# A change to a kernel

A Trainium2 kernel in raw Bass. Each change is traced through the code before it is run; then its result is given, and at the end why.

## The inputs

From the reference program:

~~~python
kernel_name = 'mk_macaron_d2_jaxref_r4_19f759'
~~~

The reference program's inputs, by name, type and shape:

~~~text
L0_attn_hidden_states: float32 [2, 2048, 256]
L0_attn_Wq: float32 [256, 256]
L0_attn_bq: float32 [256]
L0_attn_Wk: float32 [256, 256]
L0_attn_bk: float32 [256]
L0_attn_Wv: float32 [256, 256]
L0_attn_bv: float32 [256]
L0_attn_W1: float32 [256, 256]
L0_attn_b1: float32 [256]
L0_attn_W2: float32 [256, 16]
L0_attn_b2: float32 [16]
L0_ffn_wg: float32 [256, 8]
L0_ffn_W: float32 [8, 256, 256]
L0_ffn_b: float32 [8, 256]
L1_attn_W_in: float32 [256, 256]
L1_attn_b_in: float32 [256]
L1_attn_W_out: float32 [256, 256]
L1_attn_b_out: float32 [256]
L1_attn_decay: float32 []
L1_attn_mix: float32 []
L1_ffn_Wg: float32 [256, 8]
L1_ffn_bg: float32 [8]
L1_ffn_W1: float32 [8, 256, 256]
L1_ffn_b1: float32 [8, 256]
L1_ffn_W2: float32 [8, 256, 256]
L1_ffn_b2: float32 [8, 256]
~~~

## The kernel

This version passes the check below. Parts that the changes do not touch are left out, as marked.

~~~python
from contextlib import ExitStack
import numpy as np
import concourse.bass as bass
from concourse import mybir
ALU = mybir.AluOpType
ACT = mybir.ActivationFunctionType
AX_X = mybir.AxisListType.X
F32 = mybir.dt.float32
BF16 = mybir.dt.bfloat16
I32 = mybir.dt.int32
P = 128
B, S = 2, 2048
D = 256
KD = D // P
T = B * S
NT = T // P
TB = S // P
E = 8
# ... lines 19 to 24 stand in the diff
LN_EPS = 1e-5
STD_EPS = 1e-6
NORM_MIN = 1e-4
PHASES = ("moe0", "attn", "moe0", "moe1", "mixer", "moe1")
# ... lines 29 to 34 stand in the diff
    def __init__(self, eng, sem):
        self.eng, self.sem, self.n, self.seen = eng, sem, 0, {}
    def wait(self, *ticks):
        for tick in ticks:
            if tick is None:
                continue
            if isinstance(tick, list):
                self.wait(*tick)
                continue
            sem, value = tick
            if self.seen.get(sem.name, 0) < value:
                self.eng.wait_ge(sem, value)
                self.seen[sem.name] = value
    def done(self, instruction):
        instruction.then_inc(self.sem, 1)
        self.n += 1
        return (self.sem, self.n)
    def last(self):
        return (self.sem, self.n) if self.n else None
class Transfers:
    def __init__(self, queue, sems):
        self.queue, self.sems, self.count, self.i = queue, sems, [0] * len(sems), 0
    def start(self, issue):
        k = self.i % len(self.sems)
        self.i += 1
        self.queue.wait((self.sems[k], self.count[k]) if self.count[k] else None)
        issue().then_inc(self.sems[k], 16)
        self.count[k] += 16
        return (self.sems[k], self.count[k])
    def all(self):
        return [(s, c) for s, c in zip(self.sems, self.count) if c]
# ... lines 66 to 68 left out
def build(nc, ctx, a, out):
    def sb(name, shape, dt=F32):
        return ctx.enter_context(nc.sbuf_tensor(name, shape, dt))
# ... lines 72 to 77 left out
    sp = Queue(nc.sync, sem("sp_done"))
    loads = Transfers(sp, [sem(f"load{i}") for i in range(12)])
    stores = Transfers(sp, [sem(f"store{i}") for i in range(8)])
    scatters = Transfers(pool, [sem(f"scatter{i}") for i in range(8)])
    gathers = Transfers(pool, [sem(f"gather{i}") for i in range(8)])
    def load(dst, src, *after):
        sp.wait(*after)
        return loads.start(lambda: nc.sync.dma_start(dst, src))
# ... lines 86 to 116 stand in the diff
    ONESF = sb("ones_f", [P, P])
    HALF = sb("half_col", [P, 1])
# ... lines 119 to 135 stand in the diff
    def take_bank(choice=range(6)):
        choice = list(choice)
        b = choice[turn[0] % len(choice)]
        turn[0] += 1
        pe.wait(bank_free[b])
# ... lines 141 to 161 stand in the diff
                                                  allow_small_or_imprecise_dtypes=True)
    io(REV[:, :], [[-1, E]], E, 0)
# ... lines 164 to 199 stand in the diff
                bn_free[t % 8] = done = dve.done(nc.vector.bn_aggr(MV[:, t, :], STATS[:, t % 8, :]))
            act.wait(done, consts)
            lo, hi = g[0], g[-1] + 1
            root = act.done(nc.scalar.activation(SD[:, lo:hi], MV[:, lo:hi, 1], ACT.Sqrt, bias=EPS[:, 0:1]))
            return lo, hi, root
        pending = statistics(groups[0])
        for i, g in enumerate(groups):
            lo, hi, root = pending
            if i + 1 < len(groups):
                pending = statistics(groups[i + 1])
            dve.wait(root)
            dve.wait(dve.done(nc.vector.reciprocal(RSTD[:, lo:hi], SD[:, lo:hi])))
            for t in g:
                yield t, dve.done(nc.vector.tensor_scalar(dest(t), X[:, t, :], MV[:, t, 0:1], RSTD[:, t:t + 1],
                                                          ALU.subtract, ALU.mult))
# ... lines 215 to 234 stand in the diff
            pair = t // 2
            b = take_bank()
            pe.wait(tick)
# ... lines 238 to 241 left out
            turned = pe.done(ins)
            act.wait(turned, st["xtr_free"][pair % 3])
            evacuated[pair] = bank_free[b] = act.done(nc.scalar.activation(
# ... lines 245 to 370 stand in the diff
        def expert_pair(j):
            e = (2 * j) // (CAP // P)
            b = take_bank()
            pe.wait(xst_ready[j], weights)
# ... lines 375 to 377 left out
                                           start=(k == 0), stop=(k == KD - 1))
            xst_free[j % ring] = pe.done(ins)
            dve.wait(pe.last(), ys_free[j % ring], weights, st["arena_free"])
# ... lines 381 to 389 stand in the diff
            if j + 2 < n_pairs:
                fetch(j + 2)
# ... lines 392 to 402 stand in the diff
            at[0] += n
            assert at[0] <= ARENA_N
            return carve(at[0] - n, n, parts)
        ring = 3
# ... lines 407 to 413 stand in the diff
        YS = part(ring * 2 * D).rearrange("p (r i d) -> p r i d", r=ring, i=2)
        w_of = lambda name, k: a[name][:, k * P:(k + 1) * P, :].rearrange("e p f -> p e f")
        weights = [load(W[:, k, :].rearrange("p (e f) -> p e f", e=E), w_of(name, k), st["arena_free"])
                   for W, name in ((W1, "w1"), (W2, "w2")) for k in range(KD)]
        BR = carve(L1 + 2 * KD * E * D + E * D, E * D, 1)
        PART = carve(L1 + 2 * KD * E * D + 2 * E * D, E * D // 2, 1).bitcast(BF16)
        for n, name in enumerate(("b1", "b2")):
            got = load(BR, a[name], st["arena_free"], dve.last() if n else None)
            dve.wait(got, st["arena_free"])
            for i in range(3):
                dve.wait(dve.done(nc.vector.tensor_copy(PART, BR)))
                placed = load(B3[n][i:i + 1, :], PART, dve.last())
                if i < 2:
                    dve.wait(dve.done(nc.vector.tensor_tensor(BR, BR, PART, ALU.subtract)))
# ... lines 428 to 453 stand in the diff
            act.wait(*after)
            return act.done(nc.scalar.activation(o, i, ACT.Copy))
        def copy_dve(o, i, *after):
            dve.wait(*after)
            return dve.done(nc.vector.tensor_copy(o, i))
        def layer(j, SRC, W, bias, src):
            r = j % ring
            b = take_bank()
# ... lines 462 to 468 stand in the diff
                    nc.tensor.matmul(psum[b][:, i * D:(i + 1) * D], SRC[:, r, i, k, :], W[:, k, where],
                                     start=(k == 0), stop=False)
# ... lines 471 to 474 left out
        def first(j):
            b = layer(j, XST, W1, B3[0], "xst")
            act.wait(pe.last(), free["hs"][j % ring])
            ready["hs"][j] = bank_free[b] = act.done(nc.scalar.activation(
                HS[:, j % ring, :, :].rearrange("p i d -> p (i d)"), psum[b][:, :], ACT.Gelu))
        def second(j):
            b = layer(j, HT, W2, B3[1], "ht")
# ... lines 482 to 489 stand in the diff
            if 0 <= j - 1 < n_pairs:
                turn_pair(j - 1, "xs", "xst", XS, XST, copy_act)
            if 0 <= j - 2 < n_pairs:
                first(j - 2)
# ... lines 494 to 503 stand in the diff
        dve.wait(st["xn_free"])
        def dest(t):
            pair = (t - batch * TB) // 2
            dve.wait(st["xtr_free"][pair % 3])
            return LNR[:, pair % 3, t % 2, :]
        for t, tick in layernorm(list(range(batch * TB, (batch + 1) * TB)), dest):
            if t % 2 == 0:
                continue
            pair = (t - batch * TB) // 2
            b = take_bank()
            pe.wait(tick, consts)
# ... lines 515 to 519 left out
            act.wait(pe.last())
            bank_free[b] = act.done(nc.scalar.activation(
                XT[:, :, 2 * pair * P:2 * (pair + 1) * P], psum[b][:, :].rearrange("p (k c) -> p k c", k=KD), ACT.Copy))
            ticks[2 * pair] = ticks[2 * pair + 1] = bank_free[b]
# ... lines 524 to 529 stand in the diff
        at = [0]
        def part(n, parts=P):
            at[0] += n
            assert at[0] <= ARENA_N, at[0]
            return carve(at[0] - n, n, parts)
        VOP_F = part(TB * H * VP // 2)
        VOP = VOP_F.bitcast(BF16).rearrange("p (t h c) -> p t h c", t=TB, h=H)
# ... lines 537 to 541 left out
        HM = VOP_F[:, 0:2 * H * D].rearrange("p (s h l d) -> p s h l d", s=2, h=H, l=S // P)
# ... lines 543 to 564 left out
        free = st["arena_free"]
# ... lines 566 to 572 left out
        for q in (pe, dve, act):
            q.wait(wt, free)
        pool.wait(free)
# ... lines 576 to 583 left out
        def prepare(batch):
# ... lines 585 to 588 left out
            dve.wait(dve.done(nc.vector.tensor_reduce(MEANS, XT[:, :, :], AX_X, ALU.add)))
# ... lines 590 to 615 left out
            def turn_rows(i):
                s, c = steps[i]
                pe.wait(by_head[s])
                for half in range(2):
                    b = take_bank()
                    for j in range(2):
                        row = HM[:, s, 4 * c + 2 * half + j, :, :].rearrange("p l d -> p (l d)")
# ... lines 623 to 640 left out
            def score(i):
# ... lines 642 to 703 left out
            for g in range(TB // 4):
# ... lines 705 to 738 left out
                rows = lambda n: VOP[:, tt, :, n * VC:(n + 1) * VC].rearrange("p t h c -> p (t h) c")
                u = U[:, r, :, :, :].rearrange("p t h c -> p (t h) c")
                act.wait(whole, vop_free)
                hi = act.done(nc.scalar.activation(rows(0), u, ACT.Copy))
# ... lines 743 to 747 left out
                lo = dve.done(nc.vector.tensor_tensor(rows(2), u, rows(1), ALU.subtract))
# ... lines 749 to 757 left out
            dve.wait(pe.done(ins), cb_zero, act.last())
            bank_free[b] = dve.done(nc.vector.tensor_copy(CB[0:2 * DH, :], psum[b][0:2 * DH, 0:H]))
            return dict(q_stored=q_stored, z_read=z_read, nkt=nkt, parts=parts_done, cb=bank_free[b])
        def spread_q(hh, info):
            last = [sign_made[k] for k in sign_made if hh - 2 >= 0 and k // TB == hh - 2]
            act_dve = last + (info["z_read"] if hh % H < 2 else [])
            qb_ready[hh] = load(QB[:, hh % 2, :], zq_rows[hh, :].partition_broadcast(P), info["q_stored"], act_dve)
        def sign_tile(hh, kt, info):
            g = hh * TB + kt
            h = hh % H
            after = [qb_ready[hh], pe_tile.get(g - RING)]
            if kt in ACT_KT:
                act.wait(after, info["nkt"], info["parts"])
                sign_made[g] = act.done(nc.scalar.activation(SG[:, g % RING, :], QB[:, hh % 2, :], ACT.Sign,
                                                             bias=NKT[:, kt, h:h + 1]))
            else:
                dve.wait(after, info["nkt"], info["parts"])
                sign_made[g] = dve.done(nc.vector.tensor_scalar(SG[:, g % RING, :], QB[:, hh % 2, :], KTM[:, kt, h:h + 1],
                                                                0.5, ALU.is_gt, ALU.subtract))
        def accumulate(hh, kt, chunks, info):
            g = hh * TB + kt
            pe.wait(sign_made[g], info["parts"])
            for c in chunks:
                b = bank_of(hh, c)
                if kt == 0:
                    pe.wait(bank_free[b])
# ... lines 784 to 793 left out
        turned, summed = {}, {}
        def turn_back(hh, c):
            b = 6 + c % 2
            pe.wait(evac[hh, c], bank_free[b])
# ... lines 798 to 803 left out
        def sum_parts(hh, c):
            b = 6 + c % 2
            dve.wait(turned[hh, c], a_free[hh % 2])
# ... lines 807 to 810 left out
        def norm_first(hh):
# ... lines 812 to 814 left out
            pool.wait(pool.done(nc.gpsimd.tensor_tensor(N1[:, r, :], A[:, r, :, 2 * DH], q, ALU.mult)))
            norm[hh] = pool.done(nc.gpsimd.tensor_tensor(N2[:, r, :], N1[:, r, :], A[:, r, :, 2 * DH + 1], ALU.subtract))
            pool.wait(pool.done(nc.gpsimd.tensor_tensor(CT, A[:, r, :, 0:DH], q.unsqueeze(2).broadcast_to([P, TB, DH]),
                                                        ALU.mult)))
            pool.wait(pool.done(nc.gpsimd.tensor_tensor(CT, CT, A[:, r, :, DH:2 * DH], ALU.subtract)))
# ... lines 820 to 824 left out
        def add_context(hh):
            r, batch, h = hh % 2, hh // H, hh % H
            pool.wait(norm[hh])
            pool.wait(pool.done(nc.gpsimd.tensor_tensor(CT, CT, N1[:, r, :].unsqueeze(2).broadcast_to([P, TB, DH]), ALU.mult)))
# ... lines 829 to 841 left out
        for batch in range(B):
# ... lines 843 to 864 left out
            for t in range(batch * TB, (batch + 1) * TB):
                x_ready[t] = pool.last()
# ... lines 867 to 872 stand in the diff
        def part(n, parts=P):
            at[0] += n
            assert at[0] <= ARENA_N, at[0]
            return carve(at[0] - n, n, parts)
# ... lines 877 to 885 left out
        free = st["arena_free"]
# ... lines 887 to 892 left out
        for q in (pe, dve, act):
            q.wait(wt, free)
        dve.wait(dve.done(nc.vector.tensor_scalar(SCAL[:, 2:3], SCAL[:, 1:2], -1.0, 1.0, ALU.mult, ALU.add)))
        dve.wait(dve.done(nc.vector.memset(SHIFT[:, :, 0:1], 0.0)))
        tmp_free = [None] * 4
        for batch in range(B):
            xt = transposed(batch, XT, dve.last())
            dve.wait(xt, pe.last())
            dve.wait(dve.done(nc.vector.tensor_scalar(SHIFT[:, :, 1:S + 1], XT[:, :, :], SCAL[:, 2:3], None, ALU.mult)))
# ... lines 902 to 907 left out
            for m in range(KD):
                for c in range(S // BANK):
# ... lines 910 to 913 left out
                    act.wait(pe.done(ins), dve.last() if batch else None)
                    bank_free[b] = act.done(nc.scalar.activation(HT[:, m, c * BANK:(c + 1) * BANK], psum[b][:, :], ACT.Relu,
                                                                 bias=BIN[:, m:m + 1]))
                dve.wait(bank_free[b])
# ... lines 918 to 920 left out
            for pair in range(TB // 2):
# ... lines 922 to 933 left out
                pool.wait(bank_free[b])
                tmp_free[r] = pool.done(nc.gpsimd.tensor_tensor(X[:, t:t + 2, :], X[:, t:t + 2, :], TMPO[:, r, :, :], ALU.add))
                x_ready[t] = x_ready[t + 1] = tmp_free[r]
        st["xn_free"] = [pe.last(), dve.last()]
# ... lines 938 to 943 stand in the diff
    sp.wait(stores.all(), loads.all())
def kernel(**inputs):
# ... lines 946 to 948 left out
    column = lambda v: np.ascontiguousarray(v.reshape(KD, P).T)
# ... lines 950 to 970 left out
~~~

## The check

Each version is built for the chip and then run in the instruction-level simulator with its race detector on. The run must end, and the outputs must be finite and agree with the reference within bounds. A version can fail by a data race, a semaphore race, a deadlock, NaN or inf, wrong values, a read of memory that it has not written, or a refusal by the build. The simulator fills memory that was never written with NaN and refuses most reads of bytes that still belong to an earlier tile. The race detector takes semaphore waits and drains, with what follows from them, as order. Queue order serves between TensorE's matmuls and transposes, except in the row-tile case below; on another engine it does not order a compute instruction's write after an earlier compute instruction's read, whatever the distance. It also counts as data races, when nothing orders them, two engines on one PSUM bank and 32-partition quadrant, reads included; two matmuls from different row tiles of one tiling mode into one bank and quadrant; and two Pool instructions in which different Q7 cores both read or both write the same 16 partitions, the cores being counted from each operand's start partition. A wait on an engine's compute instruction covers its earlier compute instructions. Most reads of SBUF or PSUM bytes last written under another tensor's name are refused, padding included.

## Change 1, to the kernel above

~~~diff
--- before.py
+++ after.py
@@ -19,6 +19,10 @@
 CAP = T // E
 NJ0 = T // P
 NJ1 = 40
+RW = D + 1
+REGION = T + P
+SPARE = E * REGION
+GROUPS = ((0, 8), (8, 24), (24, 32))
 H = 16
 DH = D // H
 BANK = 512
@@ -29,6 +33,7 @@
 VC = 2 * DH + 2
 VP = 3 * VC
 RING = 6
+RING_X = 5
 AHEAD = 5
 ACT_KT = (1, 4, 6, 9, 11, 14)
 class Queue:
@@ -86,31 +91,32 @@
     def store(dst, src, *after):
         sp.wait(*after)
         return stores.start(lambda: nc.sync.dma_start(dst, src))
-    slots = nc.dram_tensor("slot_rows", [2 * T, D], F32, kind="Internal").ap()
-    y0 = nc.dram_tensor("moe0_rows", [NJ0 * P, D], F32, kind="Internal").ap()
-    y1 = nc.dram_tensor("moe1_rows", [NJ1 * P, D], F32, kind="Internal").ap()
+    dram = lambda name, rows, width: nc.dram_tensor(name, [rows, width], F32, kind="Internal").ap()
+    empty0 = dram("moe0_empty_slots", T, RW)
+    slots0 = dram("moe0_slots", 2 * T, RW)
+    slots1 = dram("moe1_slots", SPARE + (NJ1 - NT) * P, RW)
+    y_rows = dram("expert_rows", T + NJ1 * P, D)
     zq_rows = nc.dram_tensor("q_rows", [B * H, S], F32, kind="Internal").ap()
     X = sb("residual", [P, NT, D])
-    XN = sb("normed", [P, NT, D])
+    XN = sb("normed", [P, NT, RW])
     XTR = sb("normed_T", [P, 3, 2, KD, P])
     STATS = sb("ln_stats", [P, 8, 6])
     MV = sb("ln_mean_var", [P, NT, 2])
     SD = sb("ln_std", [P, NT])
     RSTD = sb("ln_rstd", [P, NT])
-    LG = sb("logits", [P, E, NT])
-    SC = sb("score", [P, E, NT])
-    OHF = sb("onehot", [P, E, NT])
-    OHB = sb("onehot_bf", [P, E, NT], BF16)
-    POS = sb("position", [P, E, NT])
-    CUM = sb("running", [P, E, NT])
-    TMP = sb("route_tmp", [P, E, NT])
+    GM = 16
+    LG, SC, OHF, POS, CUM, TMP = (sb(n, [P, E * GM]) for n in ("logits", "score", "onehot", "position", "running", "route_tmp"))
+    OHB = sb("onehot_bf", [P, E * GM], BF16)
+    CARRY = sb("routed_before", [P, E])
     sm = {n: sb("r_" + n, [P, NT]) for n in ("max", "rank", "den", "gate", "loc", "base", "keep", "slot")}
-    SLOT_S = sb("slot_scatter", [P, NT], I32)
-    SLOT_G = sb("slot_gather", [P, NT], I32)
+    SLOT = sb("slot_of_token", [P, NT], I32)
     CE = sb("tile_counts", [P, 4, E])
-    EXT = sb("expert_cmp", [P, NJ1, E])
-    EXF = sb("expert_f", [P, NJ1])
-    EXI = sb("expert_i", [P, NJ1], I32)
+    LE = sb("tile_cmp", [P, 3, NJ1, E])
+    TJ = sb("tile_f", [P, 4, NJ1])
+    EXI = sb("tile_expert", [P, NJ1], I32)
+    ROWI = sb("tile_row", [P, NJ1], I32)
+    PADI = sb("pad_rows", [P, E], I32)
+    PAD = sb("pad_source", [P, D + E])
     IDENT = sb("identity", [P, P])
     UTRI = sb("upper_bf", [P, P], BF16)
     ONESB = sb("ones_bf", [P, P], BF16)
@@ -119,17 +125,19 @@
     EPS = sb("eps", [P, 2])
     REV = sb("rank_of_expert", [P, E])
     ECOL = sb("expert_base", [P, E])
-    RESET = sb("scan_reset", [P, E, NT])
+    RESET = {n: sb(f"scan_reset{n}", [P, E, n]) for n in (8, 16)}
     TRASH = sb("trash_slot", [P, NT])
+    PART_ROW = sb("partition_number", [P, 1])
+    REGCOL = sb("expert_region", [P, E])
+    JROW = sb("tile_spare_row", [P, 2, NJ1])
     M128 = sb("tile_start", [P, NT])
     JCOL = sb("tile_index", [P, NJ1])
     SCH = sb("key_scale", [P, TB, H])
     WG0 = sb("wg0", [P, KD, E])
     WG1 = sb("wg1", [P, KD, E])
     BG1 = sb("bg1", [P, E])
-    ARENA_N = 31400
+    ARENA_N = 31232
     ARENA = sb("arena", [P, ARENA_N])
-    ZERO = XN
     psum = [ctx.enter_context(nc.psum_tensor(f"bank{i}", [P, BANK], F32)) for i in range(8)]
     bank_free = [None] * 8
     turn = [0]
@@ -141,21 +149,32 @@
         return b
     def carve(start, n, parts=P):
         return ARENA[0:parts, start:start + n]
-    nc.gpsimd.memset(ZERO[:, :, :], 0.0)
-    zeroed = pool.done(nc.gpsimd.memset(IDENT[:, :], 0.0))
+    x_rows = a["x"].rearrange("(t p) d -> p t d", p=P)
+    x_ready = [None] * NT
+    for lo, hi in ((0, 4), (4, 8), (8, 16), (16, 24), (24, 32)):
+        tick = load(X[:, lo:hi, :], x_rows[:, lo:hi, :])
+        for t in range(lo, hi):
+            x_ready[t] = tick
+    wg_ready = [load(WG0[:, :, :], a["wg0"].rearrange("(k p) e -> p k e", p=P)),
+                load(WG1[:, :, :], a["wg1"].rearrange("(k p) e -> p k e", p=P)),
+                load(BG1[:, :], a["bg1"].partition_broadcast(P))]
+    nc.gpsimd.memset(IDENT[:, :], 0.0)
     nc.gpsimd.memset(UTRI[:, :], 1.0)
     nc.gpsimd.memset(ONESB[:, :], 1.0)
     nc.gpsimd.memset(ONESF[:, :], 1.0)
     nc.gpsimd.memset(HALF[:, :], 0.5)
     nc.gpsimd.memset(EPS[:, 0:1], LN_EPS)
     nc.gpsimd.memset(EPS[:, 1:2], STD_EPS)
-    nc.gpsimd.memset(RESET[:, :, :], 1.0)
+    nc.gpsimd.memset(PAD[:, :], 0.0)
+    for n in RESET:
+        nc.gpsimd.memset(RESET[n][:, :, :], 1.0)
     pool.wait(pool.done(nc.gpsimd.memset(SCH[:, :, :], 2.0)))
     nc.gpsimd.affine_select(out=IDENT[:, :], in_=IDENT[:, :], compare_op=ALU.not_equal, fill=1.0, base=0,
                             pattern=[[-1, P]], channel_multiplier=1)
     nc.gpsimd.affine_select(out=UTRI[:, :], in_=UTRI[:, :], compare_op=ALU.is_ge, fill=0.0, base=-1,
                             pattern=[[1, P]], channel_multiplier=-1)
-    nc.gpsimd.memset(RESET[:, :, 0:1], 0.0)
+    for n in RESET:
+        nc.gpsimd.memset(RESET[n][:, :, 0:1], 0.0)
     for t in ACT_KT:
         nc.gpsimd.memset(SCH[:, t, :], 1.0)
     io = lambda ap, pat, base, cm: nc.gpsimd.iota(ap, pattern=pat, base=base, channel_multiplier=cm,
@@ -164,36 +183,51 @@
     io(ECOL[:, :], [[CAP, E]], 0, 0)
     io(TRASH[:, :], [[P, NT]], T, 1)
     io(M128[:, :], [[P, NT]], 0, 0)
-    consts = pool.done(io(JCOL[:, :], [[1, NJ1]], 0, 0))
-    slots_zeroed = [
-        store(slots[0:T, :].rearrange("(t p) d -> p t d", p=P), ZERO[:, :, :], zeroed),
-        store(slots[T:NJ1 * P, :].rearrange("(t p) d -> p t d", p=P), ZERO[:, 0:NJ1 - NT, :]),
-    ]
-    x_rows = a["x"].rearrange("(t p) d -> p t d", p=P)
-    x_ready = [None] * NT
-    for g in range(4):
-        tick = load(X[:, 8 * g:8 * g + 8, :], x_rows[:, 8 * g:8 * g + 8, :])
-        for t in range(8 * g, 8 * g + 8):
-            x_ready[t] = tick
-    wg_ready = [load(WG0[:, :, :], a["wg0"].rearrange("(k p) e -> p k e", p=P)),
-                load(WG1[:, :, :], a["wg1"].rearrange("(k p) e -> p k e", p=P)),
-                load(BG1[:, :], a["bg1"].partition_broadcast(P))]
+    io(PART_ROW[:, :], [[0, 1]], 0, 1)
+    io(REGCOL[:, :], [[REGION, E]], 0, 0)
+    number = lambda ap: ap[:, :, D:D + 1].bitcast(I32)[:, :, 0]
+    io(PAD[:, D:D + E].bitcast(I32), [[P, E]], T, 1)
+    io(JCOL[:, :], [[1, NJ1]], 0, 0)
+    io(JROW[:, 1, :], [[P, NJ1]], SPARE - NT * P, 0)
+    consts = pool.done(io(JROW[:, 0, :], [[P, NJ1]], 0, 0))
+    tiles = lambda ap: ap.rearrange("(t p) d -> p t d", p=P)
+    EMPTY = carve(ARENA_N - NT * RW, NT * RW).rearrange("p (t d) -> p t d", d=RW)
+    pool.wait(pool.done(nc.gpsimd.memset(EMPTY, 0.0)))
+    emptied = pool.done(io(number(EMPTY), [[P, NT]], T, 1))
+    first_slots = store(tiles(slots0[0:T, :]), EMPTY, emptied)
+    empty_made = []
+    def fill_scratch():
+        spares = EMPTY[:, E:E + NJ1 - NT, :]
+        empty_made.append(store(tiles(empty0), EMPTY))
+        ready = [store(tiles(slots1[SPARE:SPARE + (NJ1 - NT) * P, :]), spares),
+                 store(tiles(y_rows[0:T, :]), EMPTY[:, :, 0:D])]
+        st["slots_free"] = ready[:1]
+        st["y_free"] = ready
     st = {
-        "xn_free": list(slots_zeroed),
-        "slots_written": list(slots_zeroed),
-        "slots_read": [],
-        "y_read": [],
+        "xn_free": [],
+        "empty0": first_slots,
+        "slots_free": [],
+        "y_free": [],
         "arena_free": [],
         "xtr_free": [None] * 3,
     }
     def everything():
         return [q.last() for q in (pe, dve, act, pool)] + loads.all() + stores.all() + scatters.all() + gathers.all()
+    def empty_slots():
+        sp.wait(st["slots_free"], empty_made)
+        st["empty0"] = stores.start(lambda: nc.sync.dma_start(slots0[0:T, :], empty0))
+    x_pending = [None] * NT
+    def current(t):
+        if x_pending[t] is not None:
+            update, x_pending[t] = x_pending[t], None
+            update()
+        return x_ready[t]
     def layernorm(tiles, dest, group=8):
         groups = [tiles[i:i + group] for i in range(0, len(tiles), group)]
         def statistics(g):
             ticks = []
             for t in g:
-                dve.wait(x_ready[t], bn_free[t % 8])
+                dve.wait(current(t), bn_free[t % 8])
                 ticks.append(dve.done(nc.vector.bn_stats(STATS[:, t % 8, :], X[:, t, :])))
             for t, tick in zip(g, ticks):
                 dve.wait(tick)
@@ -215,20 +249,96 @@
     bn_free = [None] * 8
     def route(kind, WG):
         dve.wait(st["xn_free"])
-        logit_bank = 7
-        pe.wait(bank_free[logit_bank], wg_ready, consts)
-        normed = [None] * NT
-        evacuated = {}
+        pool.wait(st["xn_free"])
+        numbered = pool.done(nc.gpsimd.iota(number(XN), pattern=[[P, NT]], base=0, channel_multiplier=1))
+        pe.wait(bank_free[6], bank_free[7], wg_ready, consts)
+        normed, evacuated, logits_made = [None] * NT, {}, {}
+        slots = slots0 if kind == "moe0" else slots1
+        dve.wait(st.get("carry_read"))
+        dve.wait(dve.done(nc.vector.memset(CARRY[:, :], 0.0)), consts)
         def logits(pair):
             slot = pair % 3
-            pe.wait(evacuated[pair])
+            group = [i for i, (lo, hi) in enumerate(GROUPS) if lo <= 2 * pair < hi][0]
+            bank = 6 + group % 2
+            pe.wait(evacuated[pair], bank_free[bank])
             for i in range(2):
-                t = 2 * pair + i
+                t = 2 * pair + i - GROUPS[group][0]
                 for k in range(KD):
-                    ins = nc.tensor.matmul(psum[logit_bank][:, t * E:(t + 1) * E], XTR[:, slot, i, k, :], WG[:, k, :],
+                    ins = nc.tensor.matmul(psum[bank][:, t * E:(t + 1) * E], XTR[:, slot, i, k, :], WG[:, k, :],
                                            start=(k == 0), stop=(k == KD - 1))
-            st["xtr_free"][slot] = pe.done(ins)
-        for t, tick in layernorm(list(range(NT)), lambda t: XN[:, t, :]):
+            st["xtr_free"][slot] = logits_made[group] = pe.done(ins)
+        def step(ins):
+            dve.wait(dve.done(ins))
+        def place(group):
+            lo, hi = GROUPS[group]
+            n = hi - lo
+            view = lambda ap: ap[:, 0:E * n].rearrange("p (e t) -> p e t", e=E)
+            line = lambda ap: ap[:, 0:E * n]
+            by_tile = lambda ap: ap[:, 0:E * n].rearrange("p (e t) -> p t e", e=E)
+            over_e = lambda ap: ap[:, lo:hi].unsqueeze(1).broadcast_to([P, E, n])
+            over_t = lambda ap: ap.unsqueeze(2).broadcast_to([P, E, n])
+            col = {name: ap[:, lo:hi] for name, ap in sm.items()}
+            bank = 6 + group % 2
+            dve.wait(logits_made[group])
+            raw = psum[bank][:, 0:n * E].rearrange("p (t e) -> p e t", e=E)
+            if kind == "moe1":
+                step(nc.vector.tensor_tensor(view(LG), raw, over_t(BG1[:, :]), ALU.add))
+            else:
+                step(nc.vector.tensor_copy(view(LG), raw))
+            bank_free[bank] = dve.last()
+            step(nc.vector.tensor_reduce(col["max"], by_tile(LG), AX_X, ALU.max))
+            step(nc.vector.tensor_tensor(view(TMP), view(LG), over_e(sm["max"]), ALU.is_equal))
+            step(nc.vector.tensor_tensor(view(SC), view(TMP), over_t(REV[:, :]), ALU.mult))
+            step(nc.vector.tensor_reduce(col["rank"], by_tile(SC), AX_X, ALU.max))
+            step(nc.vector.tensor_tensor(view(OHB), view(SC), over_e(sm["rank"]), ALU.is_equal))
+            pe.wait(dve.last())
+            b = take_bank()
+            before, total = psum[b][:, 0:E * n], psum[b][:, E * n:2 * E * n]
+            nc.tensor.matmul(before, UTRI[:, :], line(OHB), start=True, stop=True)
+            counted = pe.done(nc.tensor.matmul(total, ONESB[:, :], line(OHB), start=True, stop=True))
+            step(nc.vector.tensor_copy(line(OHF), line(OHB)))
+            grown = None
+            if kind == "moe0":
+                step(nc.vector.tensor_tensor(view(TMP), view(LG), over_e(sm["max"]), ALU.subtract))
+                act.wait(dve.last())
+                grown = act.done(nc.scalar.activation(line(SC), line(TMP), ACT.Exp))
+            dve.wait(counted, grown)
+            step(nc.vector.tensor_tensor_scan(line(CUM), RESET[n][:, :, :].rearrange("p e t -> p (e t)"), total, 0.0,
+                                              ALU.mult, ALU.add))
+            step(nc.vector.tensor_tensor(line(POS), line(CUM), total, ALU.subtract))
+            step(nc.vector.tensor_tensor(line(POS), line(POS), before, ALU.add))
+            bank_free[b] = dve.last()
+            step(nc.vector.tensor_tensor(view(POS), view(POS), over_t(CARRY[:, :]), ALU.add))
+            step(nc.vector.tensor_tensor(CARRY[:, :], CARRY[:, :], view(CUM)[:, :, n - 1], ALU.add))
+            if kind == "moe0":
+                step(nc.vector.tensor_tensor(view(TMP), view(OHF), view(POS), ALU.mult))
+                step(nc.vector.tensor_reduce(col["loc"], by_tile(TMP), AX_X, ALU.add))
+                step(nc.vector.tensor_tensor(view(TMP), view(OHF), over_t(ECOL[:, :]), ALU.mult))
+                step(nc.vector.tensor_reduce(col["base"], by_tile(TMP), AX_X, ALU.add))
+                step(nc.vector.tensor_scalar(col["keep"], col["loc"], float(CAP), None, ALU.is_lt))
+                step(nc.vector.tensor_tensor(col["slot"], col["loc"], col["base"], ALU.add))
+                step(nc.vector.tensor_tensor(col["base"], col["slot"], TRASH[:, lo:hi], ALU.subtract))
+                step(nc.vector.tensor_tensor(col["base"], col["base"], col["keep"], ALU.mult))
+                step(nc.vector.tensor_tensor(SLOT[:, lo:hi], col["base"], TRASH[:, lo:hi], ALU.add))
+                slots_ready = dve.last()
+                step(nc.vector.tensor_reduce(col["den"], by_tile(SC), AX_X, ALU.add))
+                step(nc.vector.reciprocal(col["gate"], col["den"]))
+                step(nc.vector.tensor_tensor(col["gate"], col["gate"], col["keep"], ALU.mult))
+                step(nc.vector.tensor_scalar(col["gate"], col["gate"], 0.5, None, ALU.mult))
+            else:
+                step(nc.vector.tensor_tensor(view(POS), view(POS), over_t(REGCOL[:, :]), ALU.add))
+                step(nc.vector.tensor_tensor(view(TMP), view(OHF), view(POS), ALU.mult))
+                step(nc.vector.tensor_reduce(col["slot"], by_tile(TMP), AX_X, ALU.add))
+                step(nc.vector.tensor_copy(SLOT[:, lo:hi], col["slot"]))
+                slots_ready = dve.last()
+            pool.wait(slots_ready, numbered, st["slots_free"], st["empty0"] if kind == "moe0" else None)
+            for t in range(lo, hi):
+                pool.wait(normed[t])
+                scatters.start(lambda: nc.gpsimd.indirect_dma_start(
+                    out=slots, out_offset=bass.IndirectOffsetOnAxis(ap=SLOT[:, t:t + 1], axis=0),
+                    in_=XN[:, t, :], in_offset=None))
+        pending = list(range(len(GROUPS)))
+        for t, tick in layernorm(list(range(NT)), lambda t: XN[:, t, 0:D]):
             normed[t] = tick
             if t % 2 == 0:
                 continue
@@ -245,126 +355,95 @@
                 XTR[:, pair % 3, :, :, :].rearrange("p i k c -> p (i k c)"), psum[b][:, :], ACT.Copy))
             if pair >= 1:
                 logits(pair - 1)
+            if pending and t + 1 >= GROUPS[pending[0]][1] + 4:
+                place(pending.pop(0))
         logits(NT // 2 - 1)
-        last_logits = pe.last()
-        def step(ins):
-            dve.wait(dve.done(ins))
-        by_tile = lambda ap: ap.rearrange("p e t -> p t e")
-        over_e = lambda ap: ap.unsqueeze(1).broadcast_to([P, E, NT])
-        over_t = lambda ap: ap.unsqueeze(2).broadcast_to([P, E, NT])
-        dve.wait(last_logits)
-        raw = psum[logit_bank][:, 0:NT * E].rearrange("p (t e) -> p e t", e=E)
-        if kind == "moe1":
-            step(nc.vector.tensor_tensor(LG[:, :, :], raw, over_t(BG1[:, :]), ALU.add))
-        else:
-            step(nc.vector.tensor_copy(LG[:, :, :], raw))
-        bank_free[logit_bank] = dve.last()
-        step(nc.vector.tensor_reduce(sm["max"][:, :], by_tile(LG[:, :, :]), AX_X, ALU.max))
-        step(nc.vector.tensor_tensor(TMP[:, :, :], LG[:, :, :], over_e(sm["max"][:, :]), ALU.is_equal))
-        step(nc.vector.tensor_tensor(SC[:, :, :], TMP[:, :, :], over_t(REV[:, :]), ALU.mult))
-        step(nc.vector.tensor_reduce(sm["rank"][:, :], by_tile(SC[:, :, :]), AX_X, ALU.max))
-        step(nc.vector.tensor_tensor(OHB[:, :, :], SC[:, :, :], over_e(sm["rank"][:, :]), ALU.is_equal))
-        pe.wait(dve.last())
-        b = take_bank()
-        flat = OHB[:, :, :].rearrange("p e t -> p (e t)")
-        nc.tensor.matmul(psum[b][:, 0:E * NT], UTRI[:, :], flat, start=True, stop=True)
-        counted = pe.done(nc.tensor.matmul(psum[b][:, E * NT:2 * E * NT], ONESB[:, :], flat, start=True, stop=True))
-        step(nc.vector.tensor_copy(OHF[:, :, :], OHB[:, :, :]))
+        while pending:
+            place(pending.pop(0))
         if kind == "moe0":
-            step(nc.vector.tensor_tensor(TMP[:, :, :], LG[:, :, :], over_e(sm["max"][:, :]), ALU.subtract))
-            act.wait(dve.last())
-            grown = act.done(nc.scalar.activation(SC[:, :, :], TMP[:, :, :], ACT.Exp))
-        before, total = psum[b][:, 0:E * NT], psum[b][:, E * NT:2 * E * NT]
-        line = lambda ap: ap[:, :, :].rearrange("p e t -> p (e t)")
-        dve.wait(counted)
-        step(nc.vector.tensor_tensor_scan(line(CUM), line(RESET), total, 0.0, ALU.mult, ALU.add))
-        step(nc.vector.tensor_tensor(line(POS), line(CUM), total, ALU.subtract))
-        step(nc.vector.tensor_tensor(line(POS), line(POS), before, ALU.add))
-        bank_free[b] = dve.last()
-        slots_ready = {}
-        if kind == "moe0":
-            dve.wait(grown)
-            step(nc.vector.tensor_reduce(sm["den"][:, :], by_tile(SC[:, :, :]), AX_X, ALU.add))
-            step(nc.vector.tensor_tensor(TMP[:, :, :], OHF[:, :, :], POS[:, :, :], ALU.mult))
-            step(nc.vector.tensor_reduce(sm["loc"][:, :], by_tile(TMP[:, :, :]), AX_X, ALU.add))
-            step(nc.vector.tensor_tensor(TMP[:, :, :], OHF[:, :, :], over_t(ECOL[:, :]), ALU.mult))
-            step(nc.vector.tensor_reduce(sm["base"][:, :], by_tile(TMP[:, :, :]), AX_X, ALU.add))
-            step(nc.vector.tensor_scalar(sm["keep"][:, :], sm["loc"][:, :], float(CAP), None, ALU.is_lt))
-            step(nc.vector.tensor_tensor(sm["slot"][:, :], sm["loc"][:, :], sm["base"][:, :], ALU.add))
-            step(nc.vector.tensor_tensor(sm["base"][:, :], sm["slot"][:, :], TRASH[:, :], ALU.subtract))
-            step(nc.vector.tensor_tensor(sm["base"][:, :], sm["base"][:, :], sm["keep"][:, :], ALU.mult))
-            step(nc.vector.tensor_tensor(SLOT_S[:, :], sm["base"][:, :], TRASH[:, :], ALU.add))
-            step(nc.vector.tensor_tensor(SLOT_G[:, :], sm["slot"][:, :], sm["keep"][:, :], ALU.mult))
-            slots_ready = dve.last()
-            step(nc.vector.reciprocal(sm["gate"][:, :], sm["den"][:, :]))
-            step(nc.vector.tensor_tensor(sm["gate"][:, :], sm["gate"][:, :], sm["keep"][:, :], ALU.mult))
-            step(nc.vector.tensor_scalar(sm["gate"][:, :], sm["gate"][:, :], 0.5, None, ALU.mult))
-            return normed, slots_ready, slots_ready, None
-        cnt = CUM[:, :, NT - 1:NT].broadcast_to([P, E, NT])
-        step(nc.vector.tensor_tensor(TMP[:, :, :], cnt, over_e(M128[:, :]), ALU.is_gt))
-        step(nc.vector.tensor_reduce(CE[:, 0, :], TMP[:, :, :], AX_X, ALU.add))
+            return scatters.all(), dve.last()
+        over_j = lambda ap: ap.unsqueeze(1).broadcast_to([P, NJ1, E])
+        tile_j = JCOL[:, :].unsqueeze(2).broadcast_to([P, NJ1, E])
+        cnt = CARRY[:, :]
+        counts = LE[:, 0, 0:NT, :].rearrange("p t e -> p e t")
+        step(nc.vector.tensor_tensor(CE[:, 0, :], cnt, REGCOL[:, :], ALU.add))
+        step(nc.vector.tensor_scalar(PADI[:, :], CE[:, 0, :], PART_ROW[:, 0:1], None, ALU.add))
+        pool.wait(dve.last())
+        for e in range(E):
+            scatters.start(lambda: nc.gpsimd.indirect_dma_start(
+                out=slots, out_offset=bass.IndirectOffsetOnAxis(ap=PADI[:, e:e + 1], axis=0),
+                in_=PAD[:, e:e + RW], in_offset=None))
+        step(nc.vector.tensor_tensor(counts, cnt.unsqueeze(2).broadcast_to([P, E, NT]),
+                                     M128[:, :].unsqueeze(1).broadcast_to([P, E, NT]), ALU.is_gt))
+        step(nc.vector.tensor_reduce(CE[:, 0, :], counts, AX_X, ALU.add))
         step(nc.vector.tensor_tensor_scan(CE[:, 1, :], ONESF[:, 0:E], CE[:, 0, :], 0.0, ALU.mult, ALU.add))
         step(nc.vector.tensor_tensor(CE[:, 2, :], CE[:, 1, :], CE[:, 0, :], ALU.subtract))
-        step(nc.vector.tensor_scalar(CE[:, 3, :], CE[:, 2, :], float(P), None, ALU.mult))
-        step(nc.vector.tensor_tensor(POS[:, :, :], POS[:, :, :], over_t(CE[:, 3, :]), ALU.add))
-        step(nc.vector.tensor_tensor(TMP[:, :, :], OHF[:, :, :], POS[:, :, :], ALU.mult))
-        step(nc.vector.tensor_reduce(sm["slot"][:, :], by_tile(TMP[:, :, :]), AX_X, ALU.add))
-        step(nc.vector.tensor_copy(SLOT_S[:, :], sm["slot"][:, :]))
-        slots_ready = dve.last()
-        step(nc.vector.tensor_tensor(EXT[:, :, :], CE[:, 1, :].unsqueeze(1).broadcast_to([P, NJ1, E]),
-                                     JCOL[:, :].unsqueeze(2).broadcast_to([P, NJ1, E]), ALU.is_le))
-        step(nc.vector.tensor_reduce(EXF[:, :], EXT[:, :, :], AX_X, ALU.add))
-        step(nc.vector.tensor_scalar(EXI[:, :], EXF[:, :], float(E - 1), None, ALU.min))
-        return normed, slots_ready, slots_ready, dve.last()
-    def scatter_rows(normed, slots_ready):
-        pool.wait(slots_ready, st["slots_read"], st["slots_written"], consts)
+        step(nc.vector.tensor_tensor(LE[:, 1, :, :], over_j(CE[:, 1, :]), tile_j, ALU.is_le))
+        step(nc.vector.tensor_reduce(TJ[:, 0, :], LE[:, 1, :, :], AX_X, ALU.add))
+        step(nc.vector.tensor_scalar(EXI[:, :], TJ[:, 0, :], float(E - 1), None, ALU.min))
+        step(nc.vector.tensor_scalar(CE[:, 3, :], CE[:, 2, :], -float(P), None, ALU.mult))
+        step(nc.vector.tensor_tensor(CE[:, 3, :], CE[:, 3, :], REGCOL[:, :], ALU.add))
+        step(nc.vector.tensor_tensor(LE[:, 2, :, :], over_j(CE[:, 2, :]), tile_j, ALU.is_le))
+        step(nc.vector.tensor_tensor(LE[:, 0, :, :], LE[:, 2, :, :], LE[:, 1, :, :], ALU.subtract))
+        step(nc.vector.tensor_reduce(TJ[:, 1, :], LE[:, 0, :, :], AX_X, ALU.add))
+        step(nc.vector.tensor_tensor(LE[:, 2, :, :], LE[:, 0, :, :], over_j(CE[:, 3, :]), ALU.mult))
+        step(nc.vector.tensor_reduce(TJ[:, 2, :], LE[:, 2, :, :], AX_X, ALU.add))
+        step(nc.vector.tensor_tensor(TJ[:, 3, :], JROW[:, 0, :], JROW[:, 1, :], ALU.subtract))
+        step(nc.vector.tensor_tensor(TJ[:, 3, :], TJ[:, 3, :], TJ[:, 1, :], ALU.mult))
+        step(nc.vector.tensor_tensor(TJ[:, 3, :], TJ[:, 3, :], JROW[:, 1, :], ALU.add))
+        step(nc.vector.tensor_tensor(ROWI[:, :], TJ[:, 3, :], TJ[:, 2, :], ALU.add))
+        return scatters.all(), dve.last()
+    def return_rows(YS_tile, number_of, *after):
+        pool.wait(*after, st["y_free"])
+        return gathers.start(lambda: nc.gpsimd.indirect_dma_start(
+            out=y_rows, out_offset=bass.IndirectOffsetOnAxis(ap=number_of, axis=0), in_=YS_tile, in_offset=None))
+    def add_rows(scale):
+        back = gathers.all()
+        last = []
+        for g in range(4):
+            got = load(XN[:, 8 * g:8 * g + 8, 0:D], tiles(y_rows[8 * g * P:8 * (g + 1) * P, :]), back)
+            last.append(got)
+            for t in range(8 * g, 8 * g + 8):
+                def update(t=t, got=got):
+                    dve.wait(got)
+                    x_ready[t] = dve.done(nc.vector.scalar_tensor_tensor(
+                        out=X[:, t, :], in0=XN[:, t, 0:D], scalar=scale(t), in1=X[:, t, :], op0=ALU.mult, op1=ALU.add))
+                x_pending[t] = update
+        st["y_free"] = last
+        st["xn_free"] = []
+    def add_everything():
         for t in range(NT):
-            pool.wait(normed[t])
-            scatters.start(lambda: nc.gpsimd.indirect_dma_start(
-                out=slots, out_offset=bass.IndirectOffsetOnAxis(ap=SLOT_S[:, t:t + 1], axis=0),
-                in_=XN[:, t, :], in_offset=None))
-        st["slots_written"] = scatters.all()
-        return scatters.all()
-    def gather_rows(rows, index, stored, scattered, scale):
-        pool.wait(stored, scattered)
-        ticks = []
-        for t in range(NT):
-            ticks.append(gathers.start(lambda: nc.gpsimd.indirect_dma_start(
-                out=XN[:, t, :], out_offset=None, in_=rows,
-                in_offset=bass.IndirectOffsetOnAxis(ap=index[:, t:t + 1], axis=0))))
-        for t in range(NT):
-            dve.wait(ticks[t])
-            x_ready[t] = dve.done(nc.vector.scalar_tensor_tensor(
-                out=X[:, t, :], in0=XN[:, t, :], scalar=scale(t), in1=X[:, t, :], op0=ALU.mult, op1=ALU.add))
-        st["y_read"] = gathers.all()
-        st["xn_free"] = [x_ready[NT - 1]]
+            current(t)
     def moe0():
         WT = carve(0, KD * E * D).rearrange("p (k e f) -> p k e f", k=KD, e=E)
         BB = carve(4096, E * D).rearrange("p (e f) -> p e f", e=E)
         ring = 3
-        XS = carve(6144, ring * 2 * D).rearrange("p (r i d) -> p r i d", r=ring, i=2)
-        XST = carve(6144 + 1536, ring * 2 * D).rearrange("p (r i k c) -> p r i k c", r=ring, i=2, k=KD)
-        YS = carve(6144 + 3072, ring * 2 * D).rearrange("p (r i d) -> p r i d", r=ring, i=2)
+        XS = carve(9216, RING_X * 2 * RW).rearrange("p (r i d) -> p r i d", r=RING_X, i=2)
+        XST = carve(6144, ring * 2 * D).rearrange("p (r i k c) -> p r i k c", r=ring, i=2, k=KD)
+        YS = carve(6144 + 1536, ring * 2 * D).rearrange("p (r i d) -> p r i d", r=ring, i=2)
         weights = [load(WT[:, k, :, :], a["w0t"][:, k * P:(k + 1) * P, :].rearrange("e p f -> p e f"), st["arena_free"])
                    for k in range(KD)]
         weights.append(load(BB[:, :, :], a["b0"].partition_broadcast(P)))
-        normed, slots_ready, index_ready, _ = route("moe0", WG0)
-        gate_ready = dve.last()
-        scattered = scatter_rows(normed, slots_ready)
-        xs_free, xst_free, ys_free = [None] * ring, [None] * ring, [None] * ring
+        if st["empty0"] is None:
+            empty_slots()
+        if not empty_made:
+            fill_scratch()
+        scattered, gate_ready = route("moe0", WG0)
+        st["empty0"] = None
+        xs_free, xst_free, ys_free = [None] * RING_X, [None] * ring, [None] * ring
         n_pairs = NJ0 // 2
-        rows = lambda ap, j: ap[2 * j * P:2 * (j + 1) * P, :].rearrange("(i p) d -> p i d", p=P)
-        xs_ready, xst_ready, stored = {}, {}, []
+        xs_ready, xst_ready = {}, {}
         def fetch(j):
-            xs_ready[j] = load(XS[:, j % ring, :, :], rows(slots, j), scattered, xs_free[j % ring])
+            xs_ready[j] = load(XS[:, j % RING_X, :, :], tiles(slots0[2 * j * P:2 * (j + 1) * P, :]), scattered,
+                               xs_free[j % RING_X])
         def turn_pair(j):
             b = take_bank()
             pe.wait(xs_ready[j])
             for i in range(2):
                 for k in range(KD):
                     ins = nc.tensor.transpose(psum[b][:, (2 * i + k) * P:(2 * i + k + 1) * P],
-                                              XS[:, j % ring, i, k * P:(k + 1) * P], IDENT[:, :])
-            xs_free[j % ring] = pe.done(ins)
+                                              XS[:, j % RING_X, i, k * P:(k + 1) * P], IDENT[:, :])
+            pe.done(ins)
             act.wait(pe.last(), xst_free[j % ring], st["arena_free"])
             xst_ready[j] = bank_free[b] = act.done(nc.scalar.activation(
                 XST[:, j % ring, :, :, :].rearrange("p i k c -> p (i k c)"), psum[b][:, :], ACT.Copy))
@@ -381,9 +460,10 @@
             bank_free[b] = dve.done(nc.vector.tensor_tensor(
                 YS[:, j % ring, :, :], psum[b][:, :].rearrange("p (i f) -> p i f", i=2),
                 BB[:, e, :].unsqueeze(1).broadcast_to([P, 2, D]), ALU.add))
-            ys_free[j % ring] = store(rows(y0, j), YS[:, j % ring, :, :], bank_free[b], st["y_read"])
-            stored.append(ys_free[j % ring])
-        for j in range(min(2, n_pairs)):
+            ys_free[j % ring] = [return_rows(YS[:, j % ring, i, :], XS[:, j % RING_X, i, D:D + 1].bitcast(I32),
+                                             bank_free[b], xs_ready[j]) for i in range(2)]
+            xs_free[j % RING_X] = ys_free[j % ring]
+        for j in range(2):
             fetch(j)
         turn_pair(0)
         for j in range(n_pairs):
@@ -392,11 +472,9 @@
             if j + 1 < n_pairs:
                 turn_pair(j + 1)
             expert_pair(j)
-        st["slots_read"] = list(xs_ready.values())[-12:]
-        dve.wait(gate_ready)
-        pool.wait(index_ready)
-        gather_rows(y0, SLOT_G, stored[-8:], scattered, lambda t: sm["gate"][:, t:t + 1])
-    L1 = 10752
+        st["slots_free"] = scattered + list(xs_ready.values())[-12:]
+        add_rows(lambda t: sm["gate"][:, t:t + 1])
+    L1 = 9216 + RING_X * 2 * RW
     def moe1():
         at = [L1]
         def part(n, parts=P):
@@ -407,7 +485,7 @@
         W1 = part(KD * E * D).rearrange("p (k n) -> p k n", k=KD)
         W2 = part(KD * E * D).rearrange("p (k n) -> p k n", k=KD)
         B3 = [part(E * D // 2, 3).bitcast(BF16) for _ in range(2)]
-        XS = part(ring * 2 * D).rearrange("p (r i d) -> p r i d", r=ring, i=2)
+        XS = part(RING_X * 2 * RW).rearrange("p (r i d) -> p r i d", r=RING_X, i=2)
         XST = part(ring * 2 * D).rearrange("p (r i k c) -> p r i k c", r=ring, i=2, k=KD)
         HS = part(ring * 2 * D).rearrange("p (r i d) -> p r i d", r=ring, i=2)
         HT = part(ring * 2 * D).rearrange("p (r i k c) -> p r i k c", r=ring, i=2, k=KD)
@@ -428,26 +506,33 @@
                 dve.wait(placed)
                 weights.append(placed)
         scratch_free = weights[-1]
-        normed, slots_ready, index_ready, experts_ready = route("moe1", WG1)
-        scattered = scatter_rows(normed, slots_ready)
+        if not empty_made:
+            fill_scratch()
+        scattered, tiles_ready = route("moe1", WG1)
         n_pairs = NJ1 // 2
-        rows = lambda ap, j: ap[2 * j * P:2 * (j + 1) * P, :].rearrange("(i p) d -> p i d", p=P)
-        free = {n: [None] * ring for n in ("xs", "xst", "hs", "ht", "ys")}
+        free = {n: [None] * RING_X for n in ("xs", "xst", "hs", "ht", "ys")}
         ready = {n: {} for n in ("xs", "xst", "hs", "ht")}
-        stored, column = [], {}
+        column = {}
         act.wait(scratch_free)
         dve.wait(scratch_free)
         def fetch(j):
-            ready["xs"][j] = load(XS[:, j % ring, :, :], rows(slots, j), scattered, free["xs"][j % ring], scratch_free)
+            sp.wait(tiles_ready)
+            ready["xs"][j] = []
+            for i in range(2):
+                row = nc.sync.value_load(ROWI[0:1, 2 * j + i:2 * j + i + 1], min_val=0, max_val=SPARE + (NJ1 - NT - 1) * P)
+                ready["xs"][j].append(load(XS[:, j % RING_X, i, :], slots1[bass.ds(row, P), :], scattered,
+                                           free["xs"][j % RING_X], scratch_free))
         def turn_pair(j, src, dst, SRC, DST, copy):
-            r = j % ring
+            r, rs = j % ring, j % (RING_X if src == "xs" else ring)
             b = take_bank()
             pe.wait(ready[src][j])
             for i in range(2):
                 for k in range(KD):
                     ins = nc.tensor.transpose(psum[b][:, (2 * i + k) * P:(2 * i + k + 1) * P],
-                                              SRC[:, r, i, k * P:(k + 1) * P], IDENT[:, :])
-            free[src][r] = pe.done(ins)
+                                              SRC[:, rs, i, k * P:(k + 1) * P], IDENT[:, :])
+            turned = pe.done(ins)
+            if src != "xs":
+                free[src][r] = turned
             ready[dst][j] = bank_free[b] = copy(DST[:, r, :, :, :].rearrange("p i k c -> p (i k c)"), psum[b][:, :],
                                                 pe.last(), free[dst][r])
         def copy_act(o, i, *after):
@@ -462,7 +547,7 @@
             pe.wait(ready[src][j], weights)
             for i in range(2):
                 if (j, i) not in column:
-                    pe.wait(experts_ready)
+                    pe.wait(tiles_ready)
                     column[j, i] = nc.tensor.value_load(EXI[0:1, 2 * j + i:2 * j + i + 1], min_val=0, max_val=E - 1) * D
                 where = bass.ds(column[j, i], D)
                 for k in range(KD):
@@ -482,8 +567,9 @@
             dve.wait(pe.last(), free["ys"][j % ring])
             bank_free[b] = dve.done(nc.vector.tensor_copy(YS[:, j % ring, :, :].rearrange("p i d -> p (i d)"),
                                                           psum[b][:, :]))
-            free["ys"][j % ring] = store(rows(y1, j), YS[:, j % ring, :, :], bank_free[b], st["y_read"])
-            stored.append(free["ys"][j % ring])
+            free["ys"][j % ring] = free["xs"][j % RING_X] = [
+                return_rows(YS[:, j % ring, i, :], XS[:, j % RING_X, i, D:D + 1].bitcast(I32),
+                            bank_free[b], ready["xs"][j]) for i in range(2)]
         for j in range(n_pairs + 3):
             if j < n_pairs:
                 fetch(j)
@@ -494,10 +580,10 @@
             if 0 <= j - 3 < n_pairs:
                 turn_pair(j - 3, "hs", "ht", HS, HT, copy_dve)
                 second(j - 3)
-        st["slots_read"] = list(ready["xs"].values())[-12:]
-        pool.wait(index_ready)
-        gather_rows(y1, SLOT_S, stored[-8:], scattered, lambda t: 0.5)
+        st["slots_free"] = scattered + [x for j in range(n_pairs - 6, n_pairs) for x in ready["xs"][j]]
+        add_rows(lambda t: 0.5)
     def transposed(batch, XT, xt_free):
+        act.wait([x_ready[t] for t in range(NT)])
         LNR = XTR[:, :, :, :, :].rearrange("p r i k c -> p r i (k c)")
         ticks = [None] * TB
         act.wait(xt_free)
@@ -524,6 +610,9 @@
         return ticks
     def attention():
         xn = XN[:, :, :].rearrange("p t d -> p (t d)")
+        add_everything()
+        if "moe0" in PHASES[PHASES.index("attn"):]:
+            empty_slots()
         XT = xn[:, 0:4096].rearrange("p (k n) -> p k n", k=KD)
         PT = xn[:, 4096:6144].rearrange("p (r m n) -> p r m n", r=2, m=KD)
         GT = xn[:, 6144:8192].rearrange("p (r m n) -> p r m n", r=2, m=KD)
@@ -867,6 +956,7 @@
         st["xn_free"] = [pe.last(), act.last()]
     def mixer():
         xn = XN[:, :, :].rearrange("p t d -> p (t d)")
+        add_everything()
         XT = xn[:, 0:4096].rearrange("p (k n) -> p k n", k=KD)
         INP = xn[:, 4096:8192].rearrange("p (k n) -> p k n", k=KD)
         at = [0]
@@ -938,6 +1028,7 @@
     for phase in PHASES:
         {"moe0": moe0, "attn": attention, "moe1": moe1, "mixer": mixer}[phase]()
         st["arena_free"] = everything()
+    add_everything()
     o_rows = out.rearrange("(t p) d -> p t d", p=P)
     for g in range(4):
         store(o_rows[:, 8 * g:8 * g + 8, :], X[:, 8 * g:8 * g + 8, :], [x_ready[t] for t in range(8 * g, 8 * g + 8)])
~~~

### Trace

1. The diff, hunk by hunk.
- Constants: `RW = 257`, `REGION = 4224`, `SPARE = 33792`, `GROUPS`, `RING_X = 5`.
- Allocations: DRAM `empty0`, `slots0`, `slots1`, `y_rows`; `XN` rows of 257; routing tiles `[P, 128]`; new `CARRY`, `SLOT`, `LE`, `TJ`, `ROWI`, `PADI`, `PAD`, `RESET[8/16]`, `PART_ROW`, `REGCOL`, `JROW`; `ARENA_N` 31232.
- Setup: X loads moved up; Pool memsets and iotas; `EMPTY` at the arena's end; `fill_scratch`, `empty_slots`; deferred updates through `x_pending`/`current`.
- `route`: Pool numbers column 256 of `XN`; logits in banks 6 and 7; `place(group)` routes and scatters; moe1 tail computes `PADI`, `EXI`, `ROWI`.
- `return_rows` (scatter into `y_rows`), `add_rows` (load back into `XN`).
- `moe0`, `moe1`: `XS` ring of 5, new carve offsets, `L1`, `value_load` on SP.
- `transposed`, `attention`, `mixer`, tail: `add_everything`, `empty_slots`, an `act.wait`.

2. SBUF, bytes per partition. Arena 124928 (was 125600); X 32768; XN 32896; XTR 6144; routing tiles 6×512+256 = 3328 (was 6656); LE 3840 (EXT was 1280); PAD 1056; TJ 640; RESET 768 (was 1024); JROW 320; ROWI 160; small columns about 130; one slot tile of 128 removed. Net change is about +0.6 KiB. The passing limit is not printed, so a refusal for space cannot be shown.

3. Arena offsets. moe0: XST 6144..7680, YS 7680..9216, XS 9216..11786 = `L1`. moe1: W1, W2 8192 → 19978; B3 2048 → 22026; XS 2570 → 24596; four rings of 1536 → 30740 ≤ 31232. BR at 22026..24074, PART 24074..25098, both under XS/XST and covered by `scratch_free`. `EMPTY` is 23008..31232; its stores happen in the first moe0, which uses nothing above 11786, and the next phase waits `everything()`, which includes `stores.all()`. No overlap in time.

4. Pool setup. The first `nc.gpsimd.memset(IDENT...)` lost its `done`, but `pool.wait(pool.done(memset(SCH)))` covers all earlier Pool instructions, `PAD` and `RESET` included, before `affine_select`, `RESET[n][:, :, 0:1]` and the `PAD[:, D:D + E]` iota. `EMPTY`: memset, `pool.wait`, iota, `emptied`; `first_slots` waits `emptied`, and later SP stores follow that wait on the same sequencer. Ordered.

5. `fill_scratch` against `first_slots`: both only read `EMPTY`. It sets `slots_free` to the spare store and `y_free` to both. `place` has `pool.wait(slots_ready, numbered, st["slots_free"], st["empty0"])`, so scatters into `slots0[0:T]` follow the fill. Dropped tokens go to `TRASH` rows T..2T-1, unique per token.

6. Logit banks. Group 0 (pairs 0..3) uses bank 6, group 1 (pairs 4..11) bank 7, group 2 (pairs 12..15) bank 6. `place(0)` fires at t+1 ≥ 12, t = 11, after `logits(4)`; `logits_made[0]` holds pair 3. It sets `bank_free[6]` before `logits(12)` at t = 27. `place(1)` fires at t = 27 after `logits(12)`; its DVE read is on bank 7, PE writes bank 6. `place(2)` follows `logits(15)`. Each `start=True` group of two matmuls finishes before the next begins, so cleared bits lose nothing.

7. Reuse of routing tiles between groups. Does `place(1)` write `OHB` while PE still reads it? `dve.wait(counted, grown)` in `place(0)` precedes. `SC` written by ACT: `act.wait(dve.last())` first; the next DVE write of `TMP` follows `grown`. `CARRY` memset at the start of `route`: `st.get("carry_read")` is None, but every DVE reader was `step`-waited. `total` is the only PSUM input of each instruction. `E * n` = 128 fits `GM = 16`; `2*E*n` = 256 ≤ 512.

8. `sm["gate"]` with deferred updates. Phase 3 (moe0) leaves updates pending that read `gate[:, t]`; phase 4 is moe1, whose `place` does not write gate. After phase 1, `attention` calls `add_everything`. Safe by those calls.

9. `XN` column 256 across phases. `numbered` iota on Pool writes column D, after `pool.wait(st["xn_free"])`. In phase 4, `add_rows` of phase 3 set `xn_free = []`. Earlier readers of column D are phase 3's scatters. Does Pool wait them? `return_rows` waits `xs_ready[j]`, a load SP issued after `sp.wait(scattered)`, so the order follows transitively. The loads back write only `0:D`. After attention, `xn_free` = PE and ACT last; the left-out attention body decides whether Pool also touches `xn`.

10. Layernorm in phase 4: `current(t)` issues the update reading `XN[:, t, 0:D]`; `dve.wait(current(t))` waits its tick, and `tensor_scalar(dest(t))` comes later on DVE, so the write follows the read. The loads into `XN` wait `back = gathers.all()`, which follows the scatters as in step 9; PE's transposes of `XN` precede `logits`, hence `place`, hence the scatters.

11. `attention` and `mixer` write `xn[:, 0:4096]` on ACT. The new `act.wait([x_ready[t] ...])` in `transposed` orders this after all updates. PT, GT and INP are written later, behind layernorm and PE ticks or DVE's own waits on `x_ready` for batch 0; INP covers tiles 16..31, and `dve.wait(xt, ...)` goes through ACT's wait on every update. Covered.

12. `empty_slots` in `attention`: `sp.wait(st["slots_free"], empty_made)`; `slots_free` has the scatters and the last 12 fetches, one per load semaphore, and `Transfers.start` waits each semaphore's earlier count. Phase 3 finds `empty0` set and skips the refill.

13. `XS` ring. `xs_free` is now the return scatters, which follow DVE's add, the matmuls and ACT's copy after the transposes. moe0: `fetch(j+2)` needs `xs_free` of pair j-3, already issued: j = 3 fetches pair 5 into slot 0, freed by `expert_pair(0)`. moe1: `fetch(j)` needs `second(j-5)`, issued at trip j-2. No cycle.

14. `y_rows` indices. Unfilled moe0 slot s carries T+s, 4096..8191, within 9216 rows. moe1 pads: `PAD[:, e:e + RW]` ends at column e+256, number T+128e+p, up to 5119. Spares are `EMPTY` tiles 8..15: T+1024..T+2047. Distinct. Pads of expert e fill rows cnt..cnt+127; only the one partial tile reads them, so no number is returned twice. cnt+127 ≤ 4223 stays inside the region.

15. `ROWI`. For a used tile: 128j − 128·start + REGION·e. Unused j: `SPARE − 4096 + 128j`. At least 32 tiles are used, so j ≥ 32 gives SPARE..SPARE+896, equal to `max_val`. Values below 2^24, exact. Used tiles are at most 32+7 = 39 < 40. Pad scatter versus token scatters: disjoint rows; versus earlier fetches: `slots_free` waited in `place`. Phase 6's `slots_free` comes from phase 4; phase 4's stores of spares are covered by `arena_free` chains from phase 1.

16. Dropped tokens in phase 3 read stale finite `y_rows` times gate 0; the first pass reads zeros from `fill_scratch`. `return_rows` waits `y_free`, the previous loads. `ROWI`/`EXI` rewrite in phase 6 follows SP's and PE's reads through `everything()` chains on DVE (`dve.wait(got, st["arena_free"])`). `SLOT` and `PADI` rewrites likewise follow it or, in phase 3, `attention`'s `q.wait(wt, free)`.

17. Weighing. No certain fault was found. The riskiest new access is the Pool iota into `XN` column 256 in phase 4 with an empty `xn_free`, closed by `pool.wait(*after, ...)` on `xs_ready[j]`, whose load waited `scattered`. Remaining risks are the left-out attention lines and builder checks on the integer-output DVE instructions. The version is expected to pass.

Verdict before the run: it passes the check (chance of passing: 66 in 100).

### Result

The version passed the check.

## Why change 1 passed

A near version failed with a data race:

~~~text
RaceCondition: Single-core race (core 0)
WRITE(expert_rows) without proper synchronization with prior op WRITE(expert_rows) that updates gather6 to 144, but this WRITE only waited on gather6 >= 128. Both are SDMA packets (numbered per (queue, engine) ring, over the whole run, in the order their producers registered them): prior is packet #174 on SWDGE queue 0 (qPoolDynamic) engine 5; current is packet #177 on SWDGE queue 0 (qPoolDynamic) engine 0: different SDMA engines of one queue, and nothing but a waited semaphore orders packets across engines. Remedy: wait the earlier DMA's semaphore before issuing the later one, or keep every p [cut]
[cut]
~~~

From that version to this one:

~~~diff
--- before.py
+++ after.py
@@ -117,5 +117,5 @@
     ROWI = sb("tile_row", [P, NJ1], I32)
     PADI = sb("pad_rows", [P, E], I32)
-    PAD = sb("pad_source", [P, 1, RW])
+    PAD = sb("pad_source", [P, D + E])
     IDENT = sb("identity", [P, P])
     UTRI = sb("upper_bf", [P, P], BF16)
@@ -166,5 +166,5 @@
     nc.gpsimd.memset(EPS[:, 0:1], LN_EPS)
     nc.gpsimd.memset(EPS[:, 1:2], STD_EPS)
-    nc.gpsimd.memset(PAD[:, :, :], 0.0)
+    nc.gpsimd.memset(PAD[:, :], 0.0)
     for n in RESET:
         nc.gpsimd.memset(RESET[n][:, :, :], 1.0)
@@ -187,5 +187,5 @@
     io(REGCOL[:, :], [[REGION, E]], 0, 0)
     number = lambda ap: ap[:, :, D:D + 1].bitcast(I32)[:, :, 0]
-    io(number(PAD), [[0, 1]], T, 1)
+    io(PAD[:, D:D + E].bitcast(I32), [[P, E]], T, 1)
     io(JCOL[:, :], [[1, NJ1]], 0, 0)
     io(JROW[:, 1, :], [[P, NJ1]], SPARE - NT * P, 0)
@@ -198,5 +198,5 @@
     empty_made = []
     def fill_scratch():
-        spares = EMPTY[:, 0:NJ1 - NT, :]
+        spares = EMPTY[:, E:E + NJ1 - NT, :]
         empty_made.append(store(tiles(empty0), EMPTY))
         ready = [store(tiles(slots1[SPARE:SPARE + (NJ1 - NT) * P, :]), spares),
@@ -373,5 +373,5 @@
             scatters.start(lambda: nc.gpsimd.indirect_dma_start(
                 out=slots, out_offset=bass.IndirectOffsetOnAxis(ap=PADI[:, e:e + 1], axis=0),
-                in_=PAD[:, 0, :], in_offset=None))
+                in_=PAD[:, e:e + RW], in_offset=None))
         step(nc.vector.tensor_tensor(counts, cnt.unsqueeze(2).broadcast_to([P, E, NT]),
                                      M128[:, :].unsqueeze(1).broadcast_to([P, E, NT]), ALU.is_gt))
~~~

The weak place is `return_rows`: the scatters into `y_rows` rotate over eight `gather` semaphores, and `Transfers.start` waits only for the same semaphore's earlier count. The rule is in the message, and the Trainium skill's "DMA: Bandwidth & Descriptors" agrees: only a waited semaphore orders DMA packets across engines. Returns in flight together must therefore name disjoint rows, filler rows included.

The near version wrote `io(number(PAD), [[0, 1]], T, 1)` and scattered `PAD[:, 0, :]` for every expert, so every partly filled moe1 tile returned its pads to rows T+p. Two moe0 phases issue 64 returns, 8 per semaphore, which leaves gather6 at 128; 144 is tile 6 of the first moe1. The later writer is likely another expert's partial tile.

Here `io(PAD[:, D:D + E].bitcast(I32), [[P, E]], T, 1)` with `in_=PAD[:, e:e + RW]` gives expert e the numbers T+128e+p, 4096..5119 in all. `spares = EMPTY[:, E:E + NJ1 - NT, :]` moves the spare tiles to 5120..6143, clear of the new pad numbers; no run with the new pad numbers but without that move is shown. Each expert has at most one partial tile, so no row is written twice in a phase, and `st["y_free"]` orders the phases. `add_rows` reads only rows below T. The chip was not run.

The trace in hindsight. Step 14 decided it, though step 17 ranked the `XN` iota as riskiest.

False details:
- Step 2, "about +0.6 KiB": it omits the removed `EXF` (160 bytes), and the small columns come to 100 bytes, not 130; the sum is +420 bytes.
- Step 3, "its stores happen in the first moe0": `first_slots` is issued in setup; `stores.all()` covers it all the same.
- Step 7, "`total` is the only PSUM input of each instruction": one add takes `before`; each still has one.
- Step 11, "INP covers tiles 16..31": with rows of 257 it covers 15..31.
- Step 15, "phase 4's stores of spares": `fill_scratch` stores them once, in phase 1.

Steps 2, 9 and 11 rested on unprinted limits or lines. The pass settles space, integer-output DVE instructions and attention's use of `xn` for build and simulator only.

To carry over. When a change returns rows by indirect scatters over a ring of semaphores, list the index range of every source, pad and spare rows included, and check that scatters in flight together name disjoint rows or wait on each other's semaphore.
